# Removing the fp32 staging copy between PSUM and the fp16 high/low split of the transpose and Q/K chunks

A Trainium2 kernel in raw Bass, reviewed for correctness before it was run.

## The reference

~~~python
import numpy as np
import jax
import jax.numpy as jnp
def _softmax(x, axis=-1):
    return jax.nn.softmax(x, axis=axis)
def _gelu(x):
    return jax.nn.gelu(x, approximate=True)
def _silu(x):
    return jax.nn.silu(x)
def _sigmoid(x):
    return jax.nn.sigmoid(x)
def _layernorm(x, axis=-1, eps=1e-05):
    m = jnp.mean(x, axis=axis, keepdims=True)
    v = jnp.var(x, axis=axis, keepdims=True)
    return (x - m) / jnp.sqrt(v + eps)
def _scatter_add(tgt, idx, src, axis=0):
    return tgt.at[idx].add(src)
def _segment_sum(src, seg, n):
    return jax.ops.segment_sum(src, seg, n)
kernel_name = 'mk_adj_preln_d1_adj_r2_9495a3'
def setup_inputs(seed: int=0):
    np.random.seed(seed)
    _w = jnp.asarray
    def _rec_inputs():
        import jax
        import jax.numpy as jnp
        _gk = jax.random.key(seed)
        x = 7.22e-05 + 1 * jax.random.normal(jax.random.fold_in(_gk, 1), (8, 1024, 512), jnp.float32)
        _w = (1.0 + jnp.arange(1024, dtype=jnp.float32)) ** (-0.5)
        _w = _w / _w.mean()
        _pij = jnp.clip(0.00195312 * _w[:, None] * _w[None, :], 0.0, 1.0)
        _a = jax.random.uniform(jax.random.fold_in(_gk, 2), (8, 1024, 1024)) < _pij
        _a = jnp.logical_or(_a, jnp.eye(1024, dtype=bool))
        adj = _a.astype(jnp.int32)
        return (x, adj)
    x, adj = _rec_inputs()
    def _L0_gnn_setup():
        import jax, jax.numpy as jnp
        import numpy as np
        import math
        D_MODEL = 512
        N_HEADS = 16
        D_HEAD = D_MODEL // N_HEADS
        B, S = (4, 1024)
        key = jax.random.key(seed)
        ks = jax.random.split(key, 10)
        x = jax.random.normal(ks[0], (B, S, D_MODEL), dtype=jnp.float32)
        mask = jax.random.randint(ks[1], (B, S, S), 0, 2, dtype=jnp.int32)
        eye = jnp.eye(S, dtype=jnp.int32)[None]
        mask = jnp.maximum(mask, eye)
        std = 1.0 / math.sqrt(D_MODEL)
        Wq = jax.random.normal(ks[2], (D_MODEL, D_MODEL), dtype=jnp.float32) * std
        Wk = jax.random.normal(ks[3], (D_MODEL, D_MODEL), dtype=jnp.float32) * std
        Wv = jax.random.normal(ks[4], (D_MODEL, D_MODEL), dtype=jnp.float32) * std
        Wo = jax.random.normal(ks[5], (D_MODEL, D_MODEL), dtype=jnp.float32) * std
        bq = jnp.zeros((D_MODEL,), dtype=jnp.float32)
        bk = jnp.zeros((D_MODEL,), dtype=jnp.float32)
        bv = jnp.zeros((D_MODEL,), dtype=jnp.float32)
        bo = jnp.zeros((D_MODEL,), dtype=jnp.float32)
        return {'x': x, 'mask': mask, 'Wq': Wq, 'bq': bq, 'Wk': Wk, 'bk': bk, 'Wv': Wv, 'bv': bv, 'Wo': Wo, 'bo': bo}
    _L0_gnn_all = _L0_gnn_setup()
    _L0_gnn_in = {k: v for k, v in _L0_gnn_all.items() if k in ('Wq', 'bq', 'Wk', 'bk', 'Wv', 'bv', 'Wo', 'bo')}
    del _L0_gnn_all
    return {'x': x, 'adj': adj, 'L0_gnn_Wq': _L0_gnn_in['Wq'], 'L0_gnn_bq': _L0_gnn_in['bq'], 'L0_gnn_Wk': _L0_gnn_in['Wk'], 'L0_gnn_bk': _L0_gnn_in['bk'], 'L0_gnn_Wv': _L0_gnn_in['Wv'], 'L0_gnn_bv': _L0_gnn_in['bv'], 'L0_gnn_Wo': _L0_gnn_in['Wo'], 'L0_gnn_bo': _L0_gnn_in['bo']}
def reference(x, adj, L0_gnn_Wq, L0_gnn_bq, L0_gnn_Wk, L0_gnn_bk, L0_gnn_Wv, L0_gnn_bv, L0_gnn_Wo, L0_gnn_bo):
    import jax
    import jax.numpy as jnp
    def _L0_gnn_ref(x, mask, Wq, bq, Wk, bk, Wv, bv, Wo, bo):
        import jax, jax.numpy as jnp
        import numpy as np
        import math
        D_MODEL = 512
        N_HEADS = 16
        D_HEAD = D_MODEL // N_HEADS
        B, S = (4, 1024)
        b, s, _ = x.shape
        scale = 1.0 / math.sqrt(D_HEAD)
        def heads(t):
            return t.reshape(b, s, N_HEADS, D_HEAD).transpose(0, 2, 1, 3)
        q = heads(x @ Wq + bq)
        k = heads(x @ Wk + bk)
        v = heads(x @ Wv + bv)
        scores = jnp.einsum('bhqd,bhkd->bhqk', q, k) * scale
        scores = jnp.where(mask[:, None] == 0, -jnp.inf, scores)
        attn = jax.nn.softmax(scores, axis=-1)
        out = jnp.einsum('bhqk,bhkd->bhqd', attn, v)
        out = out.transpose(0, 2, 1, 3).reshape(b, s, D_MODEL)
        return out @ Wo + bo
    h = jnp.maximum(_layernorm(x, axis=-1), 0.0)
    x = x + _L0_gnn_ref(h, adj, L0_gnn_Wq, L0_gnn_bq, L0_gnn_Wk, L0_gnn_bk, L0_gnn_Wv, L0_gnn_bv, L0_gnn_Wo, L0_gnn_bo)
    return x
_drawn_inputs = setup_inputs
def setup_inputs(seed=0):
    import zlib
    import numpy as np
    out = dict(_drawn_inputs(seed))
    spreads = {'L0_gnn_bq': (0.0, 0.692),
     'L0_gnn_bk': (0.0, 0.8),
     'L0_gnn_bv': (0.0, 0.1),
     'L0_gnn_bo': (0.0, 0.1)}
    factors = {}
    for name, (base, spread) in spreads.items():
        noise = np.random.default_rng([zlib.crc32(name.encode()), seed]).standard_normal(out[name].shape)
        drawn = base * np.exp(spread * noise) if base else spread * noise
        out[name] = jnp.asarray(drawn.astype(out[name].dtype))
    for name, factor in factors.items():
        out[name] = (out[name] * factor).astype(out[name].dtype)
    return out
~~~

## The kernel before

This version passed the check below.

Parts that the change does not touch are left out, as marked.

~~~python
import concourse.bass as bass
from concourse import mybir
from contextlib import ExitStack
B, S, D, H, P = 8, 1024, 512, 16, 128
DH = D // H
DC = D // P
QT = S // P
HG = P // DH
SCALE = float(DH) ** -0.5
EPS = 1e-5
MASKED = -1e30
F32 = mybir.dt.float32
I32 = mybir.dt.int32
ALU = mybir.AluOpType
ACT = mybir.ActivationFunctionType
AX = mybir.AxisListType
def general_attention(nc, flag, x, adj, Wq, bq, Wk, bk, Wv, bv, Wo, bo, ident, out, scratch):
    qT_s, kT_s, v_s, o_s = scratch
    ctx = ExitStack()
    with ctx:
        def sb(name, shape, dt=F32):
            return ctx.enter_context(nc.sbuf_tensor("g_" + name, shape, dt))
        def sem(name):
            return ctx.enter_context(nc.semaphore("g_" + name))
# ... lines 25 to 48 left out
        ps = ctx.enter_context(nc.psum_tensor("g_ps", [P, 8, 512], F32))
# ... lines 50 to 68 left out
        WEIGHTS = 16 * 9
        TOKT = B * QT
# ... lines 71 to 117 left out
        def _(dve):
            def program():
                nc.vector.memset(eps[:], EPS).then_inc(eps_set, 1)
                dve.wait_ge(loaded, WEIGHTS)
                with dve.Fori(0, TOKT) as i:
# ... lines 123 to 127 left out
                    dve.wait_ge(rstd_ready, i + 1)
                    nc.vector.tensor_scalar(xn[:], x_in[:], mv[:, 0:1], rstd[:], ALU.subtract, ALU.mult).then_inc(xn_ready, 1)
                    dve.wait_ge(proj_ready, i + 1)
                    for n in range(2):
                        for m in range(DC):
                            last = nc.vector.tensor_scalar(qkT[n][:, m, :], ps_q[n][:, m, :], bqk[n][:, m:m + 1], None, ALU.add)
                        last.then_inc(proj_copied, 1)
                    nc.vector.tensor_tensor(v_out[:], ps_v, bv_row[:], ALU.add).then_inc(proj_copied, 1)
                    dve.wait_ge(qkv_stored, 48 * i + 48)
                with dve.Fori(0, B) as b:
                    dve.wait_ge(edges_loaded, 16 * b + 16)
                    nc.vector.tensor_scalar(bias[:], edges[:], 0.0, MASKED, ALU.is_equal, ALU.mult).then_inc(bias_ready, 1)
                    dve.wait_ge(bias_ready, b + 1)
                    nc.vector.memset(gap[:], 0.0)
                    with dve.Fori(0, H) as h:
                        for t in range(QT):
                            n = (b * H + h) * QT + t
                            dve.wait_ge(score_ready, n + 1)
                            nc.vector.tensor_tensor(masked[:], ps_s, bias[:, t, :], ALU.add).then_inc(masked_ready, 1)
                            dve.wait_ge(masked_ready, n + 1)
                            nc.vector.reduce_max(rowmax[:], masked[:], AX.X).then_inc(max_ready, 1)
# ... lines 149 to 157 left out
                with dve.Fori(0, TOKT) as i:
# ... lines 159 to 161 left out
                    dve.wait_ge(y_ready, i + 1)
                    nc.vector.tensor_tensor(y[:], ps_y, bo_row[:], ALU.add).then_inc(y_biased, 1)
                    dve.wait_ge(y_biased, i + 1)
                    nc.vector.tensor_tensor(y_out[:], y[:], x_in[:], ALU.add).then_inc(y_done, 1)
                    dve.wait_ge(y_stored, 16 * i + 16)
            gated(dve, program)
        @block.scalar
        def _(act):
            def program():
                act.wait_ge(eps_set, 1)
                with act.Fori(0, TOKT) as i:
                    act.wait_ge(mv_ready, i + 1)
                    nc.scalar.activation(lnv[:], mv[:, 1:2], ACT.Ln, bias=eps[:]).then_inc(ln_ready, 1)
                    act.wait_ge(ln_ready, i + 1)
                    nc.scalar.activation(rstd[:], lnv[:], ACT.Exp, scale=-0.5).then_inc(rstd_ready, 1)
                    act.wait_ge(xT_ready, i + 1)
                    nc.scalar.activation(hT[:], ps_t, ACT.Relu).then_inc(hT_ready, 1)
                with act.Fori(0, B * H) as u:
                    for t in range(QT):
                        n = u * QT + t
                        act.wait_ge(shift_ready, n + 1)
                        nc.scalar.activation(prob[:], masked[:], ACT.Exp, bias=shift[:], scale=SCALE, accum_out=rowsum[:]).then_inc(prob_ready, 1)
            gated(act, program)
        @block.tensor
# ... lines 186 to 228 left out
HALF = 512
UNITS = D // P
STEPS = QT
TILES = STEPS * HG
UP = 64.0
STACKED = 16 * 2 * P // DH
RING = 2 * HG
W_MAX = 120.0 / UP
LIM_W, LIM_B, LIM_N, LIM_QK = 0, 4, 5, 5 + 2 * HG
LIMITS = LIM_QK + HG
RMAX = bass.bass_isa.ReduceOp.max
BOUND_SQ = 36.0 ** 2 * 0.96
PROJ = [("q", 0), ("q", 1), ("k", 0), ("k", 1), ("v", 0), ("v", 1)]
NORMS = ("n", 0)
# ... lines 243 to 264 left out
OUTPUT_AT = {t: up * TILES + j for up in (0, 1) for j, (kind, t) in chunks_ending(up, False, False).items() if kind == "y"}
WEIGHTS_AFTER = {("t", 3): 2, ("t", 7): 3}
SQUARES_AT = {25: ("q", 0), 26: ("q", 1), 27: ("k", 0), 28: ("k", 1)}
PRO_CHUNKS = [("t", n) for n in range(QT)] + PROJ + [NORMS]
ALL = "qkvtyn"
SPLIT = "qkt"
# ... lines 271 to 280 left out
def fast_attention(nc, x, adjT, Wq, bq, Wk, bk, Wv, bv, Wo, bo, ident, headones, rowones, out, parts, flag):
    ctx = ExitStack()
    with ctx:
        def sb(name, shape, dt=F32):
            return ctx.enter_context(nc.sbuf_tensor(name, shape, dt))
        def sem(name):
            return ctx.enter_context(nc.semaphore(name))
        w_hi = [sb(f"w{n}_hi", [P, DC, D], F16) for n in "qkvo"]
        w_lo = [sb(f"w{n}_lo", [P, DC, D], F16) for n in "qkvo"]
        WQ, WK, WV, WO = range(4)
        b_in = sb("b_in", [P, 3, DC])
        b_up = sb("b_up", [P, 3, DC])
        bo_row = sb("bo_row", [P, D])
        idt = sb("idt", [P, P])
        head1 = sb("head1", [P, HG], BF16)
        ones = sb("ones", [P, 2, DH])
        eps = sb("eps", [P, 1])
        gap = sb("gap", [P, 1])
        limits = sb("limits", [P, LIMITS])
        largest = sb("largest", [P, 1])
        mask = sb("mask", [P, QT, S], BF16)
        edges = sb("edges", [P, S], I32)
        hT_hi, hT_lo = sb("hT_hi", [P, DC, S], F16), sb("hT_lo", [P, DC, S], F16)
        oT_hi, oT_lo = sb("oT_hi", [P, DC, S], F16), sb("oT_lo", [P, DC, S], F16)
        x_in = sb("x_in", [P, 2, D])
        stats, mv = sb("stats", [P, QT, 6]), sb("mv", [P, QT, 2])
        rstd = sb("rstd", [P, QT])
        y_out = sb("y_out", [P, 2, D])
        part = {c: sb(f"{c}_part", [P, 2, S], F16) for c in "qk"}
        full = sb("full", [P, 2, HALF])
        squares = sb("squares", [P, 2, S], BF16)
        norms = sb("norms", [P, 2 * QT * HG])
        stack = {c: sb(f"{c}_stack", [P, 2, HG, S], F16) for c in "qk"}
        v_sb = sb("v_sb", [P, 2, QT, P])
        ring = sb("ring", [P, RING, S])
        acc = sb("acc", [P, HG, S])
        o_raw = sb("o_raw", [P, S])
        rden = squares[:].rearrange("p j n -> p (j n)").bitcast(F32)[:, 0:HALF]
        rden_all = sb("rden_all", [P, S])
        ps = ctx.enter_context(nc.psum_tensor("ps", [P, 8, HALF], F32))
        BANK_O, BANK_D, BANK_M = 4, 6, 7
        ps_o = ps[:, BANK_O:BANK_O + 2, :].rearrange("p a n -> p (a n)")
        misc = ps[:, BANK_M, :]
        EARLY_BANKS = 4
        def early_bank(n):
            return ps[:, BANK_O + n % EARLY_BANKS, :]
        def ps_s(j):
            return ps[:, 2 * (j % 2):2 * (j % 2) + 2, :].rearrange("p a n -> p (a n)")
        names = ("squared w_loaded_0 w_loaded_1 q_stored k_stored w_hi_ready w_lo_ready const_ready const_loaded x_loaded_0 x_loaded_1 edges_loaded stack_loaded stored_0 stored_1 "
                 "chunk_ready high_ready low_ready chunk_free score_ready score_masked prob_ready pv_done sum_done den_done "
                 "o_copied ln_done rden_ready o_scaled o_hi_ready o_ready shuffled mask_ready x_stats x_mean ln_var rstd_ready "
                 "x_normed x_biased y_ready limits_ready limits_everywhere verdict_step")
# ... lines 333 to 349 left out
        def last_base():
            return chunks_before(ALL, B - 1, UNITS - 1, False)
        def unit_no(b, up):
            return b * UNITS + up
        def x_landed(eng, b, first, use, t):
            before = 1 if first else b * (3 * QT // 2) + 1 - QT // 2
            within = {"y": 0, "s": 0 if first else QT // 2, "n": QT // 2 if first else QT}[use]
            eng.wait_ge(x_loaded[t % 2], 16 * (before + within + t // 2 + 1))
        def chunk_no(b, up, first, last, kind, t):
            return chunks_before(ALL, b, up, first) + chunk_list(up, first, last).index((kind, t))
        def split_no(b, up, first, last, kind, t):
            here = chunk_list(up, first, last)
            return chunks_before(SPLIT, b, up, first) + count(SPLIT, here[:here.index((kind, t))])
        def split_parity(up, first, last, kind, t):
            if kind not in SPLIT:
                return None
            return split_no(0 if first else 2, up, first, last, kind, t) % 2
        def o_high_at(up, first):
            return 24 if up == 1 and not first else 20 if up == 3 else 9
        block = ctx.enter_context(nc.Block())
        @block.sync
        def _(sp):
            def load_x(b, t):
                sp.dma_start(x_in[:, t % 2, :], x_t[at(b), t].rearrange("a p d -> p (a d)")).then_inc(x_loaded[t % 2], 16)
            def store_parts(kind):
                sp.dma_start(parts[kind], part[kind][:]).then_inc(s[kind + "_stored"], 16)
            def load_stack(U, parity, kind):
                sp.wait_ge(s[kind + "_stored"], 16 * (U + 1))
                for quarter, hl in enumerate({"q": (0, 1, 0, 1), "k": (0, 0, 1, 1)}[kind]):
                    sp.dma_start(stack[kind][quarter * DH:(quarter + 1) * DH, parity, :, :],
                                 parts[kind][:, hl, :].rearrange("(h p) n -> p h n", h=HG)).then_inc(s["stack_loaded"], 16)
            def load_edges(b, t):
# ... lines 382 to 394 left out
            for m, bias in enumerate((bq, bk, bv)):
                sp.dma_start(b_in[:, m, :], bias).then_inc(s["const_loaded"], 16)
            sp.dma_start(bo_row[:], bo.partition_broadcast(P)).then_inc(s["const_loaded"], 16)
            sp.dma_start(idt[:], ident).then_inc(s["const_loaded"], 16)
# ... lines 399 to 405 left out
            for n, kind in enumerate("qk"):
                sp.wait_ge(s["low_ready"], QT + 2 * n + 2)
                store_parts(kind)
                load_stack(0, 0, kind)
            for t in range(5, QT):
                next_edges(t)
            def graph(b, first, last):
                for up in range(UNITS):
                    U = unit_no(b, up)
                    ending = chunks_ending(up, first, last)
                    for j in range(TILES):
# ... lines 417 to 425 left out
                        if kind in "qk" and t == 1:
                            sp.wait_ge(s["low_ready"], split_no(b, up, first, last, kind, t) + 1)
                            store_parts(kind)
                        kind, t = ending.get(j - 5, NORMS)
# ... lines 430 to 443 left out
                        if kind == "t":
                            sp.wait_ge(s["chunk_ready"], chunk_no(b, up, first, last, "t", t) + 1)
                            load_x(*((b + 1, t + 2) if t < QT - 2 else (b, t + 2 - QT)))
                        if up == UNITS - 1 and j % HG == 0 and j:
# ... lines 448 to 453 left out
            for half in range(2):
                sp.wait_ge(s["den_done"], 4 * B * UNITS)
                sp.dma_start(acc[:, 2 * half:2 * half + 2, :].rearrange("p a (c d) -> p (a c) d", d=D),
                             x_t[B - 1, QT // 2 * half:QT // 2 * (half + 1)].rearrange("t p d -> p t d")).then_inc(x_loaded[half], 16)
# ... lines 458 to 463 left out
        def _(pe):
            def chunk(b, up, first, last, kind, t, hg, piece, of):
                n = chunk_no(b, up, first, last, kind, t)
                splits = split_no(b, up, first, last, kind, t) if kind == "q" else None
                emit_chunk(n, splits, kind, t, hg, b, unit_no(b, up), piece, of)
            def emit_chunk(n, splits, kind, t, hg, b, U, piece=0, of=1, misc=misc, banks=1):
                if piece == 0:
                    chunk_waits(n, splits, kind, t, b, U, banks)
# ... lines 472 to 474 left out
            def chunk_waits(n, splits, kind, t, b, U, banks):
                if kind == "q" and t == 0:
                    pe.wait_ge(s["low_ready"], splits)
                if kind == "t":
                    pe.wait_ge(s["x_normed"], (b + 1) * QT + t + 1)
                if kind == "y":
                    pe.wait_ge(s["o_ready"], UNITS * b)
                if kind == "n":
                    pe.wait_ge(s["squared"], 4 * (U + 2))
                if not (isinstance(n, int) and n < banks) and banks < QT:
                    pe.wait_ge(s["chunk_free"], n - banks + 1)
            def chunk_products(kind, t, hg, piece, of, misc, U):
                early = isinstance(U, int) and U < 0
                cols = slice(hg * P, (hg + 1) * P)
                def wanted(index, total):
                    return of * index // total == piece
                if kind == "t":
# ... lines 492 to 525 left out
            def scores(U, up, j):
                kt, h = divmod(j, HG)
                T = U * TILES + j
# ... lines 529 to 565 left out
            def graph(b, first, last):
                for up in range(UNITS):
                    U = unit_no(b, up)
                    ending = chunks_ending(up, first, last)
                    for j in range(TILES):
                        kt, h = divmod(j, HG)
                        if j + 1 < TILES:
                            scores(U, up, j + 1)
                        elif not (last and up == UNITS - 1):
                            scores(U + 1, up + 1, 0)
                        if j <= HG and not (first and up == 0):
# ... lines 577 to 582 left out
                            pe.wait_ge(s["sum_done"], 16 * U + 8)
                        if kt == 4 and h % 2:
                            den(in_acc, h // 2, begin=h == 1)
                        if kt == 7 and h % 2:
                            den(in_ring(STEPS - 2), h // 2)
                        for at_, of, kind, t in chunk_plan(up, first, last):
                            if at_ <= j < at_ + of:
                                chunk(b, up, first, last, kind, t, (up + 1) % UNITS, j - at_, of)
            pe.wait_ge(s["const_loaded"], 16 * 7)
            for n, (kind, t) in enumerate(PRO_CHUNKS):
                if (kind, t) in PROJ[::2]:
                    pe.wait_ge(s["w_lo_ready"], "qkv".index(kind) + 1)
                emit_chunk(n, count(SPLIT, PRO_CHUNKS[:n]), kind, t, 0, -1, -1, misc=early_bank(n), banks=EARLY_BANKS)
            pe.wait_ge(s["w_lo_ready"], 4)
            pe.wait_ge(s["chunk_free"], len(PRO_CHUNKS))
            scores(0, 0, 0)
            graph(0, True, False)
            with pe.Fori(1, B - 1) as b:
                graph(b, False, False)
            graph(B - 1, False, True)
            U = B * UNITS - 1
            for m in range(HG + 1):
                tail(U, 1, m)
            base = last_base()
            for t in range(QT):
                emit_chunk(base + t, None, "y", t, 0, B, None, misc=ps[:, t, :], banks=QT)
        @block.scalar
        def _(act):
            def exp(U, j):
                act.wait_ge(s["score_masked"], U * TILES + j + 1)
                r = ring[:, slot_of(*divmod(j, HG)), :]
                nc.scalar.activation(r, r, ACT.Exp, scale=SCALE / UP / UP).then_inc(s["prob_ready"], 1)
            def chunk(n, ns, kind, t, up, hg, parity, restacked, spare, misc=misc):
                act.wait_ge(s["chunk_ready"], n + 1)
                half = slice(t * HALF, (t + 1) * HALF)
                if kind in "qkt":
                    if not (isinstance(ns, int) and ns < 2):
                        act.wait_ge(s["low_ready"], ns - 1)
                    if kind == "t":
                        nc.scalar.activation(full[:, parity, :], misc, ACT.Relu).then_inc(s["chunk_free"], 1)
                    else:
                        j = "qk".index(kind)
                        nc.scalar.activation(full[:, parity, :], misc, ACT.Identity, bias=b_up[:, j, hg:hg + 1]).then_inc(s["chunk_free"], 1)
                    act.wait_ge(s["chunk_free"], n + 1)
                    if restacked is not None:
                        act.wait_ge(s[kind + "_stored"], restacked)
                    if kind == "t":
                        high = hT_hi[:, :, t * P:(t + 1) * P]
                        nc.scalar.activation(high, full[:, parity, :].rearrange("p (c n) -> p c n", n=P), ACT.Copy).then_inc(s["high_ready"], 1)
                    else:
                        nc.scalar.activation(part[kind][:, 0, half], full[:, parity, :], ACT.Copy).then_inc(s["high_ready"], 1)
                elif kind == "v":
                    if spare is not None:
                        act.wait_ge(s["pv_done"], spare)
                    nc.scalar.activation(v_sb[:, (up + 1) % 2, t * QT // 2:(t + 1) * QT // 2, :],
                                         misc.rearrange("p (c n) -> p c n", n=P), ACT.Copy).then_inc(s["chunk_free"], 1)
            def square(ns, kind, t, normed):
                half = slice(t * HALF, (t + 1) * HALF)
                act.wait_ge(s["high_ready"], ns + 1)
                if normed is not None:
                    act.wait_ge(s["chunk_ready"], normed)
                nc.scalar.activation(squares[:, "qk".index(kind), half], part[kind][:, 0, half], ACT.Square, scale=1 / UP).then_inc(s["squared"], 1)
            def copy_o(U, half):
                if half == 0 and not (isinstance(U, int) and U == 0):
                    act.wait_ge(s["o_ready"], U)
                act.wait_ge(s["pv_done"], 16 * U + 15 + half)
                nc.scalar.activation(o_raw[:, half * HALF:(half + 1) * HALF], ps[:, BANK_O + half, :], ACT.Copy).then_inc(s["o_copied"], 1)
            def reciprocal(U):
                act.wait_ge(s["den_done"], 4 * U + 4)
                nc.scalar.activation(rden, ps[:, BANK_D, :], ACT.Ln).then_inc(s["ln_done"], 1)
                act.wait_ge(s["ln_done"], U + 1)
                nc.scalar.activation(rden, rden, ACT.Exp, scale=-1.0).then_inc(s["rden_ready"], 1)
            def o_high(U, c, y_read):
                act.wait_ge(s["o_scaled"], U + 1)
                if y_read is not None:
                    act.wait_ge(s["chunk_ready"], y_read)
                nc.scalar.activation(oT_hi[:, c, :], o_raw[:], ACT.Identity, bias=b_up[:, 2, c:c + 1]).then_inc(s["o_hi_ready"], 1)
            def rstds(g):
                act.wait_ge(s["x_mean"], g + 1)
                nc.scalar.activation(rstd[:], mv[:, :, 1], ACT.Ln, bias=eps[:]).then_inc(s["ln_var"], 1)
                act.wait_ge(s["ln_var"], g + 1)
                nc.scalar.activation(rstd[:], rstd[:], ACT.Exp, scale=-0.5).then_inc(s["rstd_ready"], 1)
            def graph(b, first, last):
                for up in range(UNITS):
                    U = unit_no(b, up)
                    ending = chunks_ending(up, first, last)
                    for j in range(TILES):
                        exp(U, j)
                        if not (first and up == 0):
# ... lines 672 to 675 left out
                            if j == o_high_at(up, first):
                                y_read = None
                                if up == 1 and not first:
                                    y_read = chunk_no(b, 1, first, last, "y", QT - 1) + 1
                                o_high(U - 1, (up - 1) % UNITS, y_read)
                        if up == 2 and j == 24 and not last:
                            rstds(b + 1)
                        if j in ending:
                            kind, t = ending[j]
                            if kind in "qkvt":
                                restacked = spare = None
                                if kind in "qk":
                                    restacked = 16 * (U + 1)
                                if kind == "v" and not (first and up == 0):
                                    spare = 16 * U
                                ns = split_no(b, up, first, last, kind, t) if kind in SPLIT else None
                                chunk(chunk_no(b, up, first, last, kind, t), ns, kind, t, up, (up + 1) % UNITS,
                                      split_parity(up, first, last, kind, t), restacked, spare)
                        if j in SQUARES_AT and ending:
                            kind, t = SQUARES_AT[j]
                            square(split_no(b, up, first, last, kind, t), kind, t,
                                   chunk_no(b, up, first, last, "q", 0))
            nc.scalar.preload_act_table_set("natural_log_exp_and_others")
            def weights_high(n):
                act.wait_ge(w_loaded[n % 2], 16 * (n // 2 + 1))
                nc.scalar.activation(w_hi[n][:], staging(n), ACT.Copy, scale=UP).then_inc(s["w_hi_ready"], 1)
            weights_high(0)
            weights_high(1)
            act.wait_ge(s["const_ready"], 4)
            rstds(0)
            for n, (kind, t) in enumerate(PRO_CHUNKS):
                if kind in "qkvt":
                    ns = count(SPLIT, PRO_CHUNKS[:n])
                    chunk(n, ns, kind, t, -1, 0, ns % 2, None, None, misc=early_bank(n))
                if (kind, t) in WEIGHTS_AFTER:
                    weights_high(WEIGHTS_AFTER[kind, t])
                if kind in "qk":
                    square(count(SPLIT, PRO_CHUNKS[:n]), kind, t, None)
            graph(0, True, False)
            with act.Fori(1, B - 1) as b:
                graph(b, False, False)
            graph(B - 1, False, True)
            U = B * UNITS - 1
            for half in range(2):
                copy_o(U, half)
            reciprocal(U)
            o_high(U, UNITS - 1, None)
        @block.vector
        def _(dve):
            def masked(U, j, very_first):
                kt, h = divmod(j, HG)
                if not (very_first and kt < 2):
                    if h == 0:
                        dve.wait_ge(s["pv_done"], 16 * U + 2 * kt - 2)
                    if kt < 2:
                        if h == 0:
                            dve.wait_ge(s["den_done"], 4 * U + kt - 2)
                    else:
                        dve.wait_ge(s["sum_done"], 16 * U + {2: 0, 3: 0, 4: 4, 5: 8, 6: 8, 7: 12}[kt] + h + 1)
                dve.wait_ge(s["score_ready"], U * TILES + j + 1)
                nc.vector.tensor_tensor(ring[:, slot_of(kt, h), :], ps_s(j), mask[:, kt, :], ALU.add).then_inc(s["score_masked"], 1)
            def chunk(n, nsplit, kind, t, g, parity, misc=misc):
                half = slice(t * HALF, (t + 1) * HALF)
                if kind in "qkt":
                    dve.wait_ge(s["high_ready"], nsplit + 1)
                else:
                    dve.wait_ge(s["chunk_ready"], n + 1)
                if kind == "t":
                    nc.vector.tensor_tensor(hT_lo[:, :, t * P:(t + 1) * P], full[:, parity, :].rearrange("p (c n) -> p c n", n=P),
                                            hT_hi[:, :, t * P:(t + 1) * P], ALU.subtract).then_inc(s["low_ready"], 1)
                elif kind in "qk":
                    nc.vector.tensor_tensor(part[kind][:, 1, half], full[:, parity, :], part[kind][:, 0, half], ALU.subtract)\
                        .then_inc(s["low_ready"], 1)
                elif kind == "n":
                    nc.vector.tensor_tensor(norms[:], misc[:, 0:2 * QT * HG], norms[:], ALU.max).then_inc(s["chunk_free"], 1)
                elif kind == "y":
                    dve.wait_ge(s["x_biased"], g * QT + t + 1)
                    if not (isinstance(g, int) and g == 0 and t < 2):
                        dve.wait_ge(stored[t % 2], 16 * (g * (QT // 2) + t // 2))
                    nc.vector.scalar_tensor_tensor(out=y_out[:, t % 2, :], in0=misc, scalar=1 / UP / UP, in1=x_in[:, t % 2, :],
                                                   op0=ALU.mult, op1=ALU.add).then_inc(s["y_ready"], 1)
                    dve.wait_ge(s["y_ready"], g * QT + t + 1)
                    nc.vector.memset(gap[:], 0.0).then_inc(s["chunk_free"], 1)
            def statistic(b, first, g, t):
                if b is None:
                    dve.wait_ge(x_loaded[t // (QT // 2)], 16)
                else:
                    x_landed(dve, b, first, "s", t)
                tile = x_first(t) if b is None else x_in[:, t % 2, :]
                nc.vector.bn_stats(stats[:, t, :], tile).then_inc(s["x_stats"], 1)
            def means(g):
                dve.wait_ge(s["x_stats"], (g + 1) * QT)
                nc.vector.memset(gap[:], 0.0)
                for t in range(QT):
                    i = nc.vector.bn_aggr(mv[:, t, :], stats[:, t, :])
                i.then_inc(s["x_mean"], 1)
            def normalise(b, first, g, t):
# ... lines 773 to 777 left out
                nc.vector.tensor_scalar(tile, tile, mv[:, t, 0:1], rstd[:, t:t + 1],
                                        ALU.subtract, ALU.mult).then_inc(s["x_normed"], 1)
            def to_mask(g, kt):
                dve.wait_ge(s["edges_loaded"], 16 * (g * QT + kt + 1))
                nc.vector.tensor_scalar(mask[:, kt, :], edges[:], 0.0, MASKED, ALU.is_equal, ALU.mult).then_inc(s["mask_ready"], 1)
            def spread(U):
                dve.wait_ge(s["rden_ready"], U + 1)
                nc.vector.memset(gap[:], 0.0)
                for half in range(2):
                    nc.vector.stream_shuffle(rden_all[:, half * HALF:(half + 1) * HALF], rden, [half] * 32).then_inc(s["shuffled"], 1)
            def scale_o(U):
                dve.wait_ge(s["shuffled"], 2 * U + 2)
                dve.wait_ge(s["o_copied"], 2 * U + 2)
                nc.vector.tensor_tensor(o_raw[:], o_raw[:], rden_all[:], ALU.mult).then_inc(s["o_scaled"], 1)
            def o_low(U, c):
                dve.wait_ge(s["o_hi_ready"], U + 1)
                nc.vector.scalar_tensor_tensor(out=oT_lo[:, c, :], in0=o_raw[:], scalar=b_up[:, 2, c:c + 1], in1=oT_hi[:, c, :],
                                               op0=ALU.add, op1=ALU.subtract).then_inc(s["o_ready"], 1)
            def graph(b, first, last):
                for up in range(UNITS):
                    U = unit_no(b, up)
                    ending = chunks_ending(up, first, last)
                    for j in range(TILES):
                        kt, h = divmod(j, HG)
                        if up == 0 and j == 0:
                            dve.wait_ge(s["mask_ready"], QT - 2 if first else (b + 1) * QT)
                        if first and up == 0 and kt >= QT - 2 and h == 0:
                            dve.wait_ge(s["mask_ready"], kt + 1)
# ... lines 806 to 819 left out
                        if first and up == 0 and j == 20:
                            nc.vector.tensor_reduce(limits[:, LIM_B:LIM_B + 1], b_up[:, 2, :], AX.X, ALU.max, apply_absolute_value=True)\
                                .then_inc(s["limits_ready"], 1)
                        if up == 2 and not last:
                            if j % 2 == 1 and j < 2 * QT:
                                statistic(b, first, b + 1, j // 2)
                            if j == 21:
                                means(b + 1)
                        if up == UNITS - 1 and not last:
                            for at_, _, kind, t in chunk_plan(up, first, last):
                                if kind == "t" and at_ - 1 == j:
                                    normalise(b, first, b + 1, t)
                            if h == HG - 1:
                                dve.wait_ge(s["score_masked"], U * TILES + j + 1)
                                to_mask(b + 1, kt)
                        for kind, t in [c for c in (ending.get(j - 2),) if c and c[0] in SPLIT] + \
                                       [c for c in (ending.get(j - 1),) if c and c[0] in "ny"]:
                            n = chunk_no(b, up, first, last, kind, t)
                            ns = split_no(b, up, first, last, kind, t) if kind in SPLIT else None
                            chunk(n, ns, kind, t, b - 1 if kind == "y" else None, split_parity(up, first, last, kind, t))
            nc.vector.memset(eps[:], EPS).then_inc(s["const_ready"], 1)
            nc.vector.memset(norms[:], 0.0).then_inc(s["const_ready"], 1)
            def weights_low(n):
                dve.wait_ge(s["w_hi_ready"], n + 1)
                nc.vector.scalar_tensor_tensor(out=w_lo[n][:], in0=staging(n), scalar=UP, in1=w_hi[n][:], op0=ALU.mult, op1=ALU.subtract)\
                    .then_inc(s["w_lo_ready"], 1)
            for t in range(QT):
                statistic(None, True, 0, t)
            dve.wait_ge(s["const_loaded"], 16 * 7)
            nc.vector.tensor_scalar(b_up[:], b_in[:], UP, None, ALU.mult).then_inc(s["const_ready"], 1)
            nc.vector.memset(gap[:], 0.0).then_inc(s["const_ready"], 1)
            dve.wait_ge(s["const_ready"], 4)
            means(0)
            weights_low(0)
            for t in range(QT):
                normalise(None, True, 0, t)
            weights_low(1)
            to_mask(0, 0)
            for n, (kind, t) in enumerate(PRO_CHUNKS):
                if kind != "v":
                    ns = count(SPLIT, PRO_CHUNKS[:n])
                    chunk(n, ns, kind, t, None, ns % 2, misc=early_bank(n))
                if (kind, t) in WEIGHTS_AFTER:
                    weights_low(WEIGHTS_AFTER[kind, t])
                if kind == "t" and t % 2:
                    to_mask(0, (t + 1) // 2)
            to_mask(0, 5)
            graph(0, True, False)
            with dve.Fori(1, B - 1) as b:
                graph(b, False, False)
            graph(B - 1, False, True)
            U = B * UNITS - 1
            spread(U)
            scale_o(U)
            o_low(U, UNITS - 1)
            base = last_base()
            for t in range(QT):
                dve.wait_ge(s["chunk_ready"], base + t + 1)
                dve.wait_ge(s["x_biased"], (B - 1) * QT + t + 1)
                nc.vector.scalar_tensor_tensor(out=x_last(t), in0=ps[:, t, :], scalar=1 / UP / UP, in1=x_last(t),
                                               op0=ALU.mult, op1=ALU.add).then_inc(s["y_ready"], 1)
            nc.vector.tensor_reduce(limits[:, LIM_N:LIM_QK].rearrange("p (j h) -> p j h", j=2), norms[:].rearrange("p (j t h) -> p j h t", j=2, t=QT),
                                    AX.X, ALU.max).then_inc(s["limits_ready"], 1)
            dve.wait_ge(s["limits_everywhere"], 1)
            nc.vector.scalar_tensor_tensor(out=limits[:, LIM_QK:LIMITS], in0=limits[:, LIM_N:LIM_N + HG], scalar=SCALE * SCALE,
# ... lines 885 to 892 left out
        def _(pool):
            def sums(U, kt, h, very_first):
# ... lines 895 to 901 left out
                first = ring[:, slot_of(kt - 1, h), :] if k == 1 else acc[:, h, :]
                nc.gpsimd.tensor_tensor(acc[:, h, :], first, ring[:, slot_of(kt, h), :], ALU.add).then_inc(s["sum_done"], 1)
            def bias_x(b, first, g, t):
                if b is None:
# ... lines 906 to 908 left out
                tile = x_last(t) if b is None else x_in[:, t % 2, :]
                nc.gpsimd.tensor_tensor(tile, tile, bo_row[:], ALU.add).then_inc(s["x_biased"], 1)
            def graph(b, first, last):
                for up in range(UNITS):
                    U = unit_no(b, up)
# ... lines 914 to 930 left out
def program(nc, x, adj, adjT, Wq, bq, Wk, bk, Wv, bv, bv_cols, Wo, bo, ident, headones, rowones, out):
    scratch = [nc.dram_tensor(n, shape, F32, kind="Internal").ap()
               for n, shape in (("qT_s", [B, D, S]), ("kT_s", [B, D, S]), ("v_s", [B, S, D]), ("o_s", [B, S, D]))]
    parts = {c: nc.dram_tensor(c + "_parts", [P, 2, S], F16, kind="Internal").ap() for c in "qk"}
    with nc.sbuf_tensor("flag", [1, 1], I32) as flag:
        fast_attention(nc, x, adjT, Wq, bq, Wk, bk, Wv, bv_cols, Wo, bo, ident, headones, rowones, out, parts, flag)
        general_attention(nc, flag[0:1, 0:1], x, adj, Wq, bq, Wk, bk, Wv, bv, Wo, bo, ident, out, scratch)
def kernel(x, adj, L0_gnn_Wq, L0_gnn_bq, L0_gnn_Wk, L0_gnn_bk, L0_gnn_Wv, L0_gnn_bv, L0_gnn_Wo, L0_gnn_bo):
# ... lines 939 to 951 left out
    args = [nc.dram_tensor(n, a.shape, mybir.dt.from_np(a.dtype), kind="ExternalInput").ap() for n, a in arrays.items()]
    out = nc.dram_tensor("out", (B, S, D), F32, kind="ExternalOutput").ap()
# ... lines 954 to 957 left out
~~~

## The change

The fast path splits each transposed, Q or K chunk into an fp16 high part and an fp16 remainder. Until now ScalarE first copied the PSUM bank to an fp32 buffer `full` and freed the bank, and both halves were computed from that copy. Now ScalarE produces the high part straight from PSUM, with the Relu or the bias folded in. VectorE forms the remainder straight from the same bank with one `scalar_tensor_tensor`, then releases the bank. This removes one ScalarE pass per chunk and the `full` buffer, and the prologue gets an extra wait for its four rotating banks.

~~~diff
--- before.py
+++ after.py
@@ -306,9 +306,8 @@
         stats, mv = sb("stats", [P, QT, 6]), sb("mv", [P, QT, 2])
         rstd = sb("rstd", [P, QT])
         y_out = sb("y_out", [P, 2, D])
         part = {c: sb(f"{c}_part", [P, 2, S], F16) for c in "qk"}
-        full = sb("full", [P, 2, HALF])
         squares = sb("squares", [P, 2, S], BF16)
         norms = sb("norms", [P, 2 * QT * HG])
         stack = {c: sb(f"{c}_stack", [P, 2, HG, S], F16) for c in "qk"}
         v_sb = sb("v_sb", [P, 2, QT, P])
@@ -359,12 +358,8 @@
             return chunks_before(ALL, b, up, first) + chunk_list(up, first, last).index((kind, t))
         def split_no(b, up, first, last, kind, t):
             here = chunk_list(up, first, last)
             return chunks_before(SPLIT, b, up, first) + count(SPLIT, here[:here.index((kind, t))])
-        def split_parity(up, first, last, kind, t):
-            if kind not in SPLIT:
-                return None
-            return split_no(0 if first else 2, up, first, last, kind, t) % 2
         def o_high_at(up, first):
             return 24 if up == 1 and not first else 20 if up == 3 else 9
         block = ctx.enter_context(nc.Block())
         @block.sync
@@ -591,8 +586,10 @@
             pe.wait_ge(s["const_loaded"], 16 * 7)
             for n, (kind, t) in enumerate(PRO_CHUNKS):
                 if (kind, t) in PROJ[::2]:
                     pe.wait_ge(s["w_lo_ready"], "qkv".index(kind) + 1)
+                if n >= QT + 4:
+                    pe.wait_ge(s["low_ready"], n - EARLY_BANKS + 1)
                 emit_chunk(n, count(SPLIT, PRO_CHUNKS[:n]), kind, t, 0, -1, -1, misc=early_bank(n), banks=EARLY_BANKS)
             pe.wait_ge(s["w_lo_ready"], 4)
             pe.wait_ge(s["chunk_free"], len(PRO_CHUNKS))
             scores(0, 0, 0)
@@ -611,27 +608,20 @@
             def exp(U, j):
                 act.wait_ge(s["score_masked"], U * TILES + j + 1)
                 r = ring[:, slot_of(*divmod(j, HG)), :]
                 nc.scalar.activation(r, r, ACT.Exp, scale=SCALE / UP / UP).then_inc(s["prob_ready"], 1)
-            def chunk(n, ns, kind, t, up, hg, parity, restacked, spare, misc=misc):
+            def chunk(n, ns, kind, t, up, hg, restacked, spare, misc=misc):
                 act.wait_ge(s["chunk_ready"], n + 1)
                 half = slice(t * HALF, (t + 1) * HALF)
                 if kind in "qkt":
-                    if not (isinstance(ns, int) and ns < 2):
-                        act.wait_ge(s["low_ready"], ns - 1)
-                    if kind == "t":
-                        nc.scalar.activation(full[:, parity, :], misc, ACT.Relu).then_inc(s["chunk_free"], 1)
-                    else:
-                        j = "qk".index(kind)
-                        nc.scalar.activation(full[:, parity, :], misc, ACT.Identity, bias=b_up[:, j, hg:hg + 1]).then_inc(s["chunk_free"], 1)
-                    act.wait_ge(s["chunk_free"], n + 1)
                     if restacked is not None:
                         act.wait_ge(s[kind + "_stored"], restacked)
                     if kind == "t":
                         high = hT_hi[:, :, t * P:(t + 1) * P]
-                        nc.scalar.activation(high, full[:, parity, :].rearrange("p (c n) -> p c n", n=P), ACT.Copy).then_inc(s["high_ready"], 1)
+                        nc.scalar.activation(high, misc.rearrange("p (c n) -> p c n", n=P), ACT.Relu).then_inc(s["high_ready"], 1)
                     else:
-                        nc.scalar.activation(part[kind][:, 0, half], full[:, parity, :], ACT.Copy).then_inc(s["high_ready"], 1)
+                        j = "qk".index(kind)
+                        nc.scalar.activation(part[kind][:, 0, half], misc, ACT.Identity, bias=b_up[:, j, hg:hg + 1]).then_inc(s["high_ready"], 1)
                 elif kind == "v":
                     if spare is not None:
                         act.wait_ge(s["pv_done"], spare)
                     nc.scalar.activation(v_sb[:, (up + 1) % 2, t * QT // 2:(t + 1) * QT // 2, :],
@@ -688,10 +678,9 @@
                                     restacked = 16 * (U + 1)
                                 if kind == "v" and not (first and up == 0):
                                     spare = 16 * U
                                 ns = split_no(b, up, first, last, kind, t) if kind in SPLIT else None
-                                chunk(chunk_no(b, up, first, last, kind, t), ns, kind, t, up, (up + 1) % UNITS,
-                                      split_parity(up, first, last, kind, t), restacked, spare)
+                                chunk(chunk_no(b, up, first, last, kind, t), ns, kind, t, up, (up + 1) % UNITS, restacked, spare)
                         if j in SQUARES_AT and ending:
                             kind, t = SQUARES_AT[j]
                             square(split_no(b, up, first, last, kind, t), kind, t,
                                    chunk_no(b, up, first, last, "q", 0))
@@ -705,9 +694,9 @@
             rstds(0)
             for n, (kind, t) in enumerate(PRO_CHUNKS):
                 if kind in "qkvt":
                     ns = count(SPLIT, PRO_CHUNKS[:n])
-                    chunk(n, ns, kind, t, -1, 0, ns % 2, None, None, misc=early_bank(n))
+                    chunk(n, ns, kind, t, -1, 0, None, None, misc=early_bank(n))
                 if (kind, t) in WEIGHTS_AFTER:
                     weights_high(WEIGHTS_AFTER[kind, t])
                 if kind in "qk":
                     square(count(SPLIT, PRO_CHUNKS[:n]), kind, t, None)
@@ -733,20 +722,24 @@
                     else:
                         dve.wait_ge(s["sum_done"], 16 * U + {2: 0, 3: 0, 4: 4, 5: 8, 6: 8, 7: 12}[kt] + h + 1)
                 dve.wait_ge(s["score_ready"], U * TILES + j + 1)
                 nc.vector.tensor_tensor(ring[:, slot_of(kt, h), :], ps_s(j), mask[:, kt, :], ALU.add).then_inc(s["score_masked"], 1)
-            def chunk(n, nsplit, kind, t, g, parity, misc=misc):
+            def chunk(n, nsplit, kind, t, g, hg, misc=misc):
                 half = slice(t * HALF, (t + 1) * HALF)
                 if kind in "qkt":
                     dve.wait_ge(s["high_ready"], nsplit + 1)
                 else:
                     dve.wait_ge(s["chunk_ready"], n + 1)
                 if kind == "t":
-                    nc.vector.tensor_tensor(hT_lo[:, :, t * P:(t + 1) * P], full[:, parity, :].rearrange("p (c n) -> p c n", n=P),
-                                            hT_hi[:, :, t * P:(t + 1) * P], ALU.subtract).then_inc(s["low_ready"], 1)
+                    nc.vector.scalar_tensor_tensor(out=hT_lo[:, :, t * P:(t + 1) * P], in0=misc.rearrange("p (c n) -> p c n", n=P), scalar=0.0,
+                                                   in1=hT_hi[:, :, t * P:(t + 1) * P], op0=ALU.max, op1=ALU.subtract).then_inc(s["low_ready"], 1)
                 elif kind in "qk":
-                    nc.vector.tensor_tensor(part[kind][:, 1, half], full[:, parity, :], part[kind][:, 0, half], ALU.subtract)\
-                        .then_inc(s["low_ready"], 1)
+                    m = "qk".index(kind)
+                    nc.vector.scalar_tensor_tensor(out=part[kind][:, 1, half], in0=misc, scalar=b_up[:, m, hg:hg + 1],
+                                                   in1=part[kind][:, 0, half], op0=ALU.add, op1=ALU.subtract).then_inc(s["low_ready"], 1)
+                if kind in SPLIT:
+                    dve.wait_ge(s["low_ready"], nsplit + 1)
+                    nc.vector.memset(gap[:], 0.0).then_inc(s["chunk_free"], 1)
                 elif kind == "n":
                     nc.vector.tensor_tensor(norms[:], misc[:, 0:2 * QT * HG], norms[:], ALU.max).then_inc(s["chunk_free"], 1)
                 elif kind == "y":
                     dve.wait_ge(s["x_biased"], g * QT + t + 1)
@@ -835,9 +828,9 @@
                         for kind, t in [c for c in (ending.get(j - 2),) if c and c[0] in SPLIT] + \
                                        [c for c in (ending.get(j - 1),) if c and c[0] in "ny"]:
                             n = chunk_no(b, up, first, last, kind, t)
                             ns = split_no(b, up, first, last, kind, t) if kind in SPLIT else None
-                            chunk(n, ns, kind, t, b - 1 if kind == "y" else None, split_parity(up, first, last, kind, t))
+                            chunk(n, ns, kind, t, b - 1 if kind == "y" else None, (up + 1) % UNITS)
             nc.vector.memset(eps[:], EPS).then_inc(s["const_ready"], 1)
             nc.vector.memset(norms[:], 0.0).then_inc(s["const_ready"], 1)
             def weights_low(n):
                 dve.wait_ge(s["w_hi_ready"], n + 1)
@@ -857,9 +850,9 @@
             to_mask(0, 0)
             for n, (kind, t) in enumerate(PRO_CHUNKS):
                 if kind != "v":
                     ns = count(SPLIT, PRO_CHUNKS[:n])
-                    chunk(n, ns, kind, t, None, ns % 2, misc=early_bank(n))
+                    chunk(n, ns, kind, t, None, 0, misc=early_bank(n))
                 if (kind, t) in WEIGHTS_AFTER:
                     weights_low(WEIGHTS_AFTER[kind, t])
                 if kind == "t" and t % 2:
                     to_mask(0, (t + 1) // 2)
~~~

## The check

The check is the build for the chip, then a run in the instruction-level simulator with its race detector on. The run must end, and the outputs must be finite and agree with the reference within bounds. The ways it can end:

A. it passes
B. a data race: two accesses to the same memory (SBUF, PSUM or DRAM) that nothing orders, a PSUM bank conflict among them
C. a semaphore race: a wait that different increments can meet, or an increment or clear that is not ordered with a wait and can change what the wait sees
D. deadlock or hang: instructions wait on each other for ever, whether the build finds the cycle, the simulator stops, or the run times out
E. NaN or inf turns up in an output or on the way
F. wrong values: finite, but they differ from the reference by more than the check allows
G. a read of memory that was never written or still holds another tile's data, or an access out of bounds
H. the build refuses the kernel: no space, an operand or instruction that the hardware rules do not allow, or a check of the builder such as low-precision accumulation
I. the chip stops the program with an error

## The review, before the run

**Who frees a bank.** Before, ScalarE incremented `chunk_free` for t, q, k and v; VectorE did so only for n and y. Now VectorE frees t, q, k, n and y, and ScalarE frees only v.

In the steady state this is harmless. `banks=1`, so chunk n waits for `chunk_free >= n`, meaning every earlier chunk. Only one increment can be pending at a time.

**The prologue, with `EARLY_BANKS = 4`.** The order is t0..t7 (0–7), q0 8, q1 9, k0 10, k1 11, v0 12, v1 13, n 14. Chunk n waits for `chunk_free >= n - 3`.
- Chunks 4–11 wait for 1..8. All those increments come from VectorE in order.
- Chunk 12 waits for 9. No v has been issued, so again only VectorE can supply it.
- Chunk 13 waits for 10. Chunks 0–8 give nine. The tenth can be VectorE's for q1 or ScalarE's for v0.
- Chunk 14 waits for 11. q1, k0, v0 and v1 can make it up in several mixes.

Nothing orders ScalarE's v0 release against VectorE's q1 release. ScalarE no longer waits on `low_ready`, and it reaches v0 after its own high parts.

The added `pe.wait_ge(s["low_ready"], n - EARLY_BANKS + 1)` asks for 9, 10 and 11. `low_ready` has one producer, so VectorE's read of chunks 8, 9 and 10 is proven complete. The PSUM data is therefore safe.

It does not settle the `chunk_free` wait, which is still there in `chunk_waits`. VectorE's `chunk_free` memset comes after `low_ready`, so it is still concurrent with v0's increment. Waits for 10 and 11 on a counter with two unordered producers are what a semaphore checker objects to, even when the data is guarded elsewhere. The old prologue had one in-order producer before each partial wait.

**PSUM readers.** ScalarE reads `misc`, then increments `high_ready`. VectorE waits for `high_ready >= nsplit + 1` before reading the same bank, so the two reads do not collide. VectorE waits for `low_ready` before the releasing memset. Safe.

**SBUF reuse.** `part[kind][:, 0, half]` is still protected by `restacked`; the store itself waits for `low_ready`. Rewriting `hT_hi` is ordered through PE's waits and `chunk_ready`. The dropped `low_ready, ns - 1` wait protected only `full`. Safe.

**`gap`.** Successive memsets that release split chunks are on VectorE, separated by a low-part instruction whose `low_ready` is waited on. Safe.

**Deadlock.** A chunk ending at tile j is now freed in VectorE iteration j+2. PE's next chunk, at tile j+1 or later, comes after `scores(U, up, j + 1)`, which at tile j+1 issues the score for j+2. So `masked` can proceed if the PV and denominator work it waits for is issued by tile j+1. Part of that schedule is not shown, which leaves some risk. `normalise` precedes `chunk` within an iteration; with transposes one or two tiles apart the order closes.

**The tail.** The final y chunks skip `chunk_free`, but `o_ready` follows every VectorE chunk read in program order. Safe.

**Operands.** Each `scalar_tensor_tensor` has one PSUM input and one SBUF input; the form is already used for y. `b_up[:, m, hg:hg + 1]` is a [P,1] fp32 scalar, and `hg` matches ScalarE's: 0 in the prologue, `(up + 1) % UNITS` later. `b_up` is ready after `const_ready >= 4`. Removed names have no visible users.

**Numerics.** High is fp16 of relu(x) or x+b. Low is max(x,0) or x+b, less high, in fp32. This is the same split as before.

**Least trust:** the `chunk_free` waits of prologue chunks 13 and 14.

Chances: A 32%, B 6%, C 46%, D 9%, E 1%, F 2%, G 1%, H 2%, I 1%.

Forecast: C.

## The result

The version failed with a semaphore race.

~~~text
SemaphoreRace: Activation (I-6094) increments semaphore 118:chunk_free from 12 to 13 and is not ordered after PE (I-778)'s wait for it >= 10, which can be met by DVE (I-7903) (incremented it to 10) and also by this update: on hardware the wait may pass after either.
~~~

## The repair

A later version passed the same check. Against the failing version:

~~~diff
--- before.py
+++ after.py
@@ -581,21 +581,21 @@
                         if kt == 7 and h % 2:
                             den(in_ring(STEPS - 2), h // 2)
                         for at_, of, kind, t in chunk_plan(up, first, last):
                             if at_ <= j < at_ + of:
                                 chunk(b, up, first, last, kind, t, (up + 1) % UNITS, j - at_, of)
             pe.wait_ge(s["const_loaded"], 16 * 7)
             for n, (kind, t) in enumerate(PRO_CHUNKS):
                 if (kind, t) in PROJ[::2]:
                     pe.wait_ge(s["w_lo_ready"], "qkv".index(kind) + 1)
-                if n >= QT + 4:
+                if n >= EARLY_BANKS:
                     pe.wait_ge(s["low_ready"], n - EARLY_BANKS + 1)
-                emit_chunk(n, count(SPLIT, PRO_CHUNKS[:n]), kind, t, 0, -1, -1, misc=early_bank(n), banks=EARLY_BANKS)
+                emit_chunk(n, count(SPLIT, PRO_CHUNKS[:n]), kind, t, 0, -1, -1, misc=early_bank(n), banks=QT)
             pe.wait_ge(s["w_lo_ready"], 4)
             pe.wait_ge(s["chunk_free"], len(PRO_CHUNKS))
             scores(0, 0, 0)
             graph(0, True, False)
             with pe.Fori(1, B - 1) as b:
                 graph(b, False, False)
             graph(B - 1, False, True)
             U = B * UNITS - 1
             for m in range(HG + 1):
~~~

## Why

**The fault.** The change gives the partial counts of `chunk_free` two producers in the prologue. VectorE now frees t, q and k chunks through `nc.vector.memset(gap[:], 0.0).then_inc(s["chunk_free"], 1)`, while ScalarE still frees v chunks at the end of its `kind == "v"` branch. PE keeps waiting on partial counts of that semaphore: `pe.wait_ge(s["chunk_free"], n - banks + 1)` with `banks=EARLY_BANKS`, which is 4.

**The arithmetic.** `PRO_CHUNKS` numbers t0 to t7 as 0 to 7, then q0 8, q1 9, k0 10, k1 11, v0 12, v1 13 and the norms 14.
- Chunks 4 to 12 wait for 1 to 9. No v chunk has been issued by then, so only VectorE can meet these waits.
- Chunk 13 (v1) waits for 10. Chunks 0 to 8 supply nine increments. The tenth can be VectorE's for q1 or ScalarE's for v0.
- Chunk 14 waits for 11 and is ambiguous in the same way. The message names only the first case.

**The message.** PE's wait for `>= 10` is therefore chunk 13's. The DVE increment to 10 is q1's, the tenth split chunk. The Activation increment must be v0's. v1's follows a `chunk_ready` count that PE can reach only after chunk 13's wait, so v1's increment is ordered after it. In that run VectorE had already counted twelve split chunks, so v0's was "from 12 to 13". PE issues v0 before it waits for chunk 13, and no line makes ScalarE's v0 increment follow that wait. The checker objects to that possibility, even though VectorE met the wait in this run.

The added `pe.wait_ge(s["low_ready"], n - EARLY_BANKS + 1)` does not remove the ambiguity. VectorE raises `low_ready` before the memset that raises `chunk_free`. After `low_ready` reaches 10, q1's release and v0's release can still come in either order. Before the change, ScalarE alone released every prologue chunk except the last, so every partial wait had one in-order producer.

**The repair.** `banks=QT` makes the `banks < QT` test in `chunk_waits` false, so no prologue chunk waits on `chunk_free`. This line removes the reported race. The remaining `pe.wait_ge(s["chunk_free"], len(PRO_CHUNKS))` asks for all 15 increments, which no partial mix can meet.

`if n >= EARLY_BANKS:` supplies the bank guard that was given up. Chunk n now waits for `low_ready >= n - 3`. All chunks from 0 to 10 are split chunks, so this count names chunk n - 4 exactly, and VectorE alone raises it. VectorE's low part comes after ScalarE's `high_ready`, so both readers of the bank are finished. With the old condition `n >= QT + 4` kept beside `banks=QT`, chunks 4 to 7 would have no guard in the code shown. Chunks 8 to 11 would still be covered by q0's wait on `low_ready` for 8 (not run).

The repair is a cure: the wait that could be met by two sources is gone, and each bank is guarded by a counter with one producer. In the steady state each chunk waits for every earlier release, so the mixed producers never gave an ambiguous count there. The repair leaves those lines alone, and the later version passed.

**Not settled.** The instruction numbers are mapped to chunks by counting, since the message prints no source line. The lines where `chunk_ready` is raised are left out.

## On a chip

By the code, only the checker objects: if v0's increment met the wait for 10 early, PE would already have passed `low_ready >= 10`, so both engines would have finished reading q1 from the bank that v1 overwrites, and chunk 14 is covered likewise by `low_ready >= 11`. The page "PSUM — Partial Sum Buffer" of the Trainium skill says an increment attached to an engine instruction fires on its completion, which this rests on; nothing was run on a chip.

## The review in hindsight

The review forecast C and named the exact wait. The deciding step was counting prologue releases per producer: "The tenth can be VectorE's for q1 or ScalarE's for v0." That is what the tool reports.

It also kept two questions apart. It found that the added `low_ready` wait proves the bank data complete, and then asked whether the `chunk_free` wait still standing in `chunk_waits` was unambiguous. "VectorE's `chunk_free` memset comes after `low_ready`, so it is still concurrent with v0's increment" answers that correctly. Its place of least trust, chunks 13 and 14, matches the fault.

It could have been surer with one more step. PE issues chunk 12 before chunk 13's wait, and nothing runs from that wait back to ScalarE's v0 release. That settles the missing order from the printed lines. Its 9% for deadlock rested on schedule lines that were left out.

## What to carry to other kernels

When a change moves the release of a shared counter from one engine to another for some kinds of work, list the producers again for every wait on it. With several producers, check that a wait asks for every increment that can have been made by then, so that no mix can meet it early; a wait for a partial count is unambiguous where every increment that could reach it comes in one known order. Adding a second wait that protects the data does not by itself make the first wait unambiguous. One cure is to replace the mixed counter with one that has a single producer; check that its numbering covers every buffer the old wait guarded and that its increment follows every reader of that buffer.
